# A change to a kernel

A Trainium2 kernel in Tile. Each change is traced through the code before it is run; then its result is given, and at the end why.

## The reference

~~~python
import numpy as np
import jax
import jax.numpy as jnp
def _softmax(x, axis=-1):
    return jax.nn.softmax(x, axis=axis)
def _gelu(x):
    return jax.nn.gelu(x, approximate=True)
def _silu(x):
    return jax.nn.silu(x)
def _sigmoid(x):
    return jax.nn.sigmoid(x)
def _layernorm(x, axis=-1, eps=1e-05):
    m = jnp.mean(x, axis=axis, keepdims=True)
    v = jnp.var(x, axis=axis, keepdims=True)
    return (x - m) / jnp.sqrt(v + eps)
def _scatter_add(tgt, idx, src, axis=0):
    return tgt.at[idx].add(src)
def _segment_sum(src, seg, n):
    return jax.ops.segment_sum(src, seg, n)
kernel_name = 'mk_gnn_preln_d2_gnn_r8_844b83'
def setup_inputs(seed: int=0):
    np.random.seed(seed)
    _w = jnp.asarray
    def _rec_inputs():
        import jax
        import jax.numpy as jnp
        _gk = jax.random.key(seed)
        x = -0.0002117 + 1 * jax.random.normal(jax.random.fold_in(_gk, 1), (6250, 512), jnp.float32)
        src = jax.random.randint(jax.random.fold_in(_gk, 2), (100000,), 0, 6250, jnp.int32)
        dst = jnp.minimum((6250 * jax.random.uniform(jax.random.fold_in(_gk, 3), (100000,)) ** 2.0).astype(jnp.int32), 49999)
        _o = jnp.argsort(dst, stable=True)
        src = src[_o]
        dst = dst[_o]
        edge_attr_8 = jax.random.uniform(jax.random.fold_in(_gk, 13), (100000, 8), jnp.float32, 0.0, 1)
        return (x, src, dst, edge_attr_8)
    x, src, dst, edge_attr_8 = _rec_inputs()
    def _L0_gnn_setup():
        import jax, jax.numpy as jnp
        import numpy as np
        N = 6250
        E = 100000
        IN_DIM = 512
        OUT_DIM = 64
        NUM_HEADS = 8
        NEG_SLOPE = 0.2
        key = jax.random.key(seed)
        ks = jax.random.split(key, 8)
        feat = jax.random.normal(ks[0], (N, IN_DIM), dtype=jnp.float32)
        dist = jax.random.uniform(ks[1], (E, NUM_HEADS), dtype=jnp.float32)
        src = jax.random.randint(ks[2], (E,), 0, N, dtype=jnp.int32)
        dst = jax.random.randint(ks[3], (E,), 0, N, dtype=jnp.int32)
        W = jax.random.normal(ks[4], (NUM_HEADS * OUT_DIM, IN_DIM), dtype=jnp.float32) / np.sqrt(IN_DIM)
        b = jax.random.normal(ks[5], (NUM_HEADS * OUT_DIM,), dtype=jnp.float32) * 0.01
        w_att_src = jax.random.normal(ks[6], (NUM_HEADS, OUT_DIM), dtype=jnp.float32)
        w_att_dst = jax.random.normal(ks[7], (NUM_HEADS, OUT_DIM), dtype=jnp.float32)
        return {'feat': feat, 'dist': dist, 'src': src, 'dst': dst, 'W': W, 'b': b, 'w_att_src': w_att_src, 'w_att_dst': w_att_dst}
    _L0_gnn_all = _L0_gnn_setup()
    _L0_gnn_in = {k: v for k, v in _L0_gnn_all.items() if k in ('W', 'b', 'w_att_src', 'w_att_dst')}
    del _L0_gnn_all
    def _L1_gnn_setup():
        import jax, jax.numpy as jnp
        import numpy as np
        N_NODES = 1250
        N_EDGES = 20000
        IN_DIM = 512
        OUT_DIM = 512
        LN_EPS = 1e-05
        key = jax.random.key(seed)
        k_x, k_src, k_ws, k_wn = jax.random.split(key, 4)
        x = jax.random.normal(k_x, (N_NODES, IN_DIM), dtype=jnp.float32)
        edge_src = jax.random.randint(k_src, (N_EDGES,), 0, N_NODES, dtype=jnp.int32)
        edge_dst = jnp.repeat(jnp.arange(N_NODES, dtype=jnp.int32), N_EDGES // N_NODES)
        deg = jnp.full((N_NODES,), float(N_EDGES // N_NODES), dtype=jnp.float32)
        scale = 1.0 / np.sqrt(IN_DIM)
        W_self = jax.random.normal(k_ws, (OUT_DIM, IN_DIM), dtype=jnp.float32) * scale
        W_neigh = jax.random.normal(k_wn, (OUT_DIM, IN_DIM), dtype=jnp.float32) * scale
        bias = jnp.zeros((OUT_DIM,), dtype=jnp.float32)
        gamma = jnp.ones((OUT_DIM,), dtype=jnp.float32)
        beta = jnp.zeros((OUT_DIM,), dtype=jnp.float32)
        return {'x': x, 'edge_src': edge_src, 'edge_dst': edge_dst, 'deg': deg, 'W_self': W_self, 'W_neigh': W_neigh, 'bias': bias, 'gamma': gamma, 'beta': beta}
    _L1_gnn_all = _L1_gnn_setup()
    _L1_gnn_in = {k: v for k, v in _L1_gnn_all.items() if k in ('W_self', 'W_neigh', 'bias', 'gamma', 'beta')}
    del _L1_gnn_all
    return {'x': x, 'src': src, 'dst': dst, 'edge_attr_8': edge_attr_8, 'L0_gnn_W': _L0_gnn_in['W'], 'L0_gnn_b': _L0_gnn_in['b'], 'L0_gnn_w_att_src': _L0_gnn_in['w_att_src'], 'L0_gnn_w_att_dst': _L0_gnn_in['w_att_dst'], 'L1_gnn_W_self': _L1_gnn_in['W_self'], 'L1_gnn_W_neigh': _L1_gnn_in['W_neigh'], 'L1_gnn_bias': _L1_gnn_in['bias'], 'L1_gnn_gamma': _L1_gnn_in['gamma'], 'L1_gnn_beta': _L1_gnn_in['beta']}
def reference(x, src, dst, edge_attr_8, L0_gnn_W, L0_gnn_b, L0_gnn_w_att_src, L0_gnn_w_att_dst, L1_gnn_W_self, L1_gnn_W_neigh, L1_gnn_bias, L1_gnn_gamma, L1_gnn_beta):
    import jax
    import jax.numpy as jnp
    def _L0_gnn_ref(feat, dist, src, dst, W, b, w_att_src, w_att_dst):
        import jax, jax.numpy as jnp
        import numpy as np
        N = 6250
        E = 100000
        IN_DIM = 512
        OUT_DIM = 64
        NUM_HEADS = 8
        NEG_SLOPE = 0.2
        h = jax.nn.leaky_relu(feat @ W.T + b, negative_slope=NEG_SLOPE)
        h = h.reshape(N, NUM_HEADS, OUT_DIM)
        e_src = jnp.sum(h * w_att_src, axis=-1)
        e_dst = jnp.sum(h * w_att_dst, axis=-1)
        e = jax.nn.leaky_relu(e_src[src] + e_dst[dst], negative_slope=NEG_SLOPE)
        m = jax.ops.segment_max(e, dst, num_segments=N)
        ex = jnp.exp(e - m[dst])
        s = jax.ops.segment_sum(ex, dst, num_segments=N)
        a = ex / s[dst] * dist
        msg = h[src] * a[:, :, None]
        out = jax.ops.segment_sum(msg, dst, num_segments=N)
        return out.reshape(N, NUM_HEADS * OUT_DIM)
    def _L1_gnn_ref(x, edge_src, edge_dst, deg, W_self, W_neigh, bias, gamma, beta):
        import jax, jax.numpy as jnp
        import numpy as np
        N_NODES = 1250
        N_EDGES = 20000
        IN_DIM = 512
        OUT_DIM = 512
        LN_EPS = 1e-05
        n = x.shape[0]
        h_self = jnp.einsum('nd,od->no', x, W_self)
        neigh_sum = jax.ops.segment_sum(x[edge_src], edge_dst, num_segments=n)
        neigh_mean = neigh_sum / jnp.maximum(deg, 1.0)[:, None]
        h_neigh = jnp.einsum('nd,od->no', neigh_mean, W_neigh)
        h = h_self + h_neigh + bias
        mu = jnp.mean(h, axis=-1, keepdims=True)
        var = jnp.mean(jnp.square(h - mu), axis=-1, keepdims=True)
        h = (h - mu) * jax.lax.rsqrt(var + LN_EPS)
        return h * gamma + beta
    deg = jnp.maximum(jax.ops.segment_sum(jnp.ones(dst.shape, jnp.float32), dst, num_segments=6250), 1.0)
    h = jnp.maximum(_layernorm(x, axis=-1), 0.0)
    x = x + _L0_gnn_ref(h, edge_attr_8, src, dst, L0_gnn_W, L0_gnn_b, L0_gnn_w_att_src, L0_gnn_w_att_dst)
    h = jnp.maximum(_layernorm(x, axis=-1), 0.0)
    x = x + _L1_gnn_ref(h, src, dst, deg, L1_gnn_W_self, L1_gnn_W_neigh, L1_gnn_bias, L1_gnn_gamma, L1_gnn_beta)
    return x
_drawn_inputs = setup_inputs
def setup_inputs(seed=0):
    import zlib
    import numpy as np
    out = dict(_drawn_inputs(seed))
    spreads = {'L1_gnn_bias': (0.0, 0.1), 'L1_gnn_gamma': (1.0, 0.2), 'L1_gnn_beta': (0.0, 0.1)}
    factors = {'L0_gnn_b': 8.0}
    for name, (base, spread) in spreads.items():
        noise = np.random.default_rng([zlib.crc32(name.encode()), seed]).standard_normal(out[name].shape)
        drawn = base * np.exp(spread * noise) if base else spread * noise
        out[name] = jnp.asarray(drawn.astype(out[name].dtype))
    for name, factor in factors.items():
        out[name] = (out[name] * factor).astype(out[name].dtype)
    return out
~~~

## The kernel

This version passes the check below. Parts that the changes do not touch are left out, as marked.

~~~python
from contextlib import ExitStack
import concourse.bass as bass
import concourse.tile as tile
from concourse import mybir
from concourse.bass import ds
from concourse._compat import with_exitstack
FT = mybir.dt.float32
FR = mybir.dt.float32r
I32 = mybir.dt.int32
AF = mybir.ActivationFunctionType
OP = mybir.AluOpType
AX = mybir.AxisListType
N, D, E, H = 6250, 512, 100000, 8
NT = 49
NP = 57 * 128
# ... lines 16 to 20 left out
NW = 66
# ... lines 22 to 33 left out
AW = 521
# ... lines 35 to 39 left out
def gnn_kernel(ctx, tc, x, srcp, dstp, attrp, wt0, b0, wsrc, wdst, wts, wtn, bias1, gamma1, beta1, out):
    nc = tc.nc
    V, A, G, S, P = nc.vector, nc.scalar, nc.gpsimd, nc.sync, nc.tensor
# ... lines 43 to 50 left out
    acc1_d = dram("acc1_d", [NP, D])
# ... lines 52 to 55 left out
    def bank(tag, bufs=1):
        if tag == "m":
            m_[0] ^= 1
            tag, bufs = ("b", "f")[m_[0]], 1
        return ps.tile([128, 512], FT, name="ps_" + tag, tag=tag, bufs=bufs)
    w_ = [0]
    def bank_w():
        w_[0] = (w_[0] + 1) % 3
        return bank("c") if w_[0] == 2 else bank("w", 2)
    def step(gen):
        return next(gen, None)
    pro = ExitStack()
    wp = pro.enter_context(tc.tile_pool(name="wp", bufs=1))
    A.preload_act_table_set("natural_log_exp_and_others")
# ... lines 70 to 87 left out
    for i in range(2):
        t_ = con.tile([128, H + 1], FT, name=f"rhsf{i}")
        V.tensor_copy(t_, diag)
        rhsf.append(t_)
    exs = []
    for i in range(2):
        t_ = con.tile([128, T, NQ, H + 1], FT, name=f"ex{i}")
        V.memset(t_, 1.0)
        exs.append(t_)
    edb = []
    for i in range(6):
        t_ = con.tile([128, NQ * H], FT, name=f"edb{i}")
        G.memset(t_, 0.0)
        edb.append(t_)
# ... lines 102 to 104 left out
    def pad_rows():
# ... lines 106 to 108 left out
        for acc, w in ((acc0_d, AW), (acc1_d, D)):
# ... lines 110 to 114 left out
    ones2 = con.tile([2, 128], FR, name="ones2")
    V.tensor_copy(ones2, ones[0:2, :])
    def load_rows(tmp, src, eng=A):
        b2 = tmp.tile([128, D], FT, name="tmp_b")[0:2]
        eng.dma_start(b2, bass.AP(tensor=src.tensor, offset=src.offset, ap=[[0, 2], [1, D]]))
        return b2
    def split_rows(keep, tmp, b2, name, eng=V):
        hi = tmp.tile([128, D], FR, name="tmp_hi")[0:2]
        eng.tensor_copy(hi, b2)
        lo = tmp.tile([128, D], FT, name="tmp_lo")[0:2]
        eng.tensor_tensor(out=lo, in0=b2, in1=hi.bitcast(FT), op=OP.subtract)
        eng.tensor_scalar(b2, hi.bitcast(FT), ident[0:2, 0:1], None, op0=OP.mult)
        rows = keep.tile([2, D], FR, name=name + "_rows")
        eng.tensor_scalar(lo, lo, ident[0:2, 1:2], None, op0=OP.mult)
        eng.tensor_tensor(out=rows, in0=lo, in1=b2, op=OP.add)
        return rows
    def load_weight(tmp, w, name, eng=A):
# ... lines 132 to 135 left out
    def split_weight(keep, raw, name, engs=(V, V, V, V)):
        hi = keep.tile([128, 4, D], FR, name=name + "_whi")
        lo = keep.tile([128, 4, D], FR, name=name + "_wlo")
        for k in range(4):
            A.activation(hi[:, k], raw[:, k], AF.Copy)
            engs[k].tensor_tensor(out=lo[:, k], in0=raw[:, k], in1=hi[:, k].bitcast(FT), op=OP.subtract)
        return hi, lo
    def rstd_of(pool, var, width, name, dest=None, n=None):
# ... lines 144 to 147 left out
        A.activation(y, v, AF.Ln)
        A.activation(y, y, AF.Exp, scale=-0.5)
# ... lines 150 to 172 left out
    dpool = pro.enter_context(tc.tile_pool(name="dpool", bufs=2))
    tmp = pro.enter_context(tc.tile_pool(name="tmp", bufs=1))
    sizes = [1, 3, 3, 2] + [5] * 8
    first = [sum(sizes[:g]) for g in range(len(sizes))]
    where = [(g, i) for g, n in enumerate(sizes) for i in range(n)]
# ... lines 178 to 189 left out
    for i, w in enumerate((wsrc, wdst)):
# ... lines 191 to 208 left out
    def i_convert():
        A.activation(dnf, dn, AF.Copy)
        yield
        A.activation(dpf, dp, AF.Copy)
# ... lines 213 to 228 left out
    def i_starts():
        yield
        yield
        p = bank("s")
# ... lines 233 to 240 left out
    def i_load():
        for q in range(NQ):
            sreg[q] = 0 if q == 0 else S.value_load(sint[0:1, q:q + 1], min_val=0, max_val=E)
            for t_, src, o in ((sn, srcp, 0), (dnn, dstp, 1), (dpp, dstp, 0)):
                S.dma_start(t_[:, q], src[ds(sreg[q] + o, ES)].rearrange("(f p e) -> p f e", p=98, e=128))
# ... lines 246 to 262 left out
    def i_float():
        for a_, b_ in ((dnnf, dnn), (snf, sn), (dppf, dpp)):
            for q in range(0, NQ, 2):
                A.activation(a_[:, q:q + 2], b_[:, q:q + 2], AF.Copy)
                yield
    dstt = ip.tile([128, NQ, NL], FT, name="dstt")
    def i_turn(srcs, dest, f):
        p = bank("z")
# ... lines 271 to 273 left out
        A.activation(dest[:, :, f * 98:f * 98 + 98], pv, AF.Copy)
# ... lines 275 to 305 left out
    def i_spread():
        for row, dest in ((br, bbs), (dfr, dfb)):
            p = bank("z")
# ... lines 309 to 380 left out
    def i_slot2():
        p = bank("s")
# ... lines 383 to 390 left out
        p2 = bank("z")
# ... lines 392 to 400 left out
    def i_slot3():
        p = bank("s")
# ... lines 403 to 419 left out
        p2 = bank("z")
# ... lines 421 to 478 left out
    def stats(t):
# ... lines 480 to 484 left out
        if by_act(t):
            junk = dpool.tile([128, D], FT, name="junk_a", bufs=1)
            A.activation(junk, xg[g][:, i], AF.Copy, scale=-1.0 / D, accum_out=av[:, i, 0:1])
            A.activation(junk, xg[g][:, i], AF.Square, bias=av[:, i, 0:1], accum_out=av[:, i, 1:2])
# ... lines 489 to 492 left out
        if i == n - 1:
            work.append(scales(g))
# ... lines 495 to 503 left out
    def product(pt, hi, lo, whi_, wlo_, last, stop=False):
        for k in range(4):
            for a_, w_ in ((hi, whi_), (hi, wlo_), (lo, whi_)):
                P.matmul(pt, a_[:, k], w_[:, k], start=not last[0], stop=stop and k == 3 and w_ is whi_ and a_ is lo)
                last[0] = True
    def norm(t):
        g, i = where[t]
        st["hn", t] = hn = dpool.tile([128, D], FT, name="hn")
        A.activation(hn, xg[g][:, i], AF.Identity, scale=rsg[g][:, i:i + 1], bias=nbg[g][:, i:i + 1])
    def turn(t):
        hn = st.pop(("hn", t))
        pt = bank("tb"[t % 2])
        for k in range(4):
            P.transpose(pt[:, k * 128:k * 128 + 128], hn[:, k * 128:k * 128 + 128], ident)
        hi = dpool.tile([128, 4, 128], FR, name="hi", bufs=4)
        A.activation(hi.rearrange("p k n -> p (k n)"), pt, AF.Relu)
        lo = dpool.tile([128, 4, 128], FR, name="lo", bufs=4)
        V.scalar_tensor_tensor(lo.rearrange("p k n -> p (k n)"), pt, 0.0, hi.rearrange("p k n -> p (k n)").bitcast(FT),
                               op0=OP.max, op1=OP.subtract)
        st["hl", t] = (hi, lo)
    def multiply(t):
        hi, lo = st.pop(("hl", t))
        pm = bank_w()
        last = [False]
        product(pm, hi, lo, whi, wlo, last)
        P.matmul(pm, ones2, brow0, start=False, stop=True)
        st["pm", t] = pm
    def mult(t):
        pm = st.pop(("pm", t))
        raw = dpool.tile([128, D], FT, name="raw")
        A.activation(raw, pm, AF.Copy)
# ... lines 535 to 544 left out
    def run(gen):
        for _ in gen:
            pass
# ... lines 548 to 576 left out
    for t in range(NT):
# ... lines 578 to 598 left out
        if t > 5:
            step(pads)
        if 1 <= t < NT - 3:
            step(tb)
        if t % 2 and 30 <= t < NT - 3:
            step(tb)
# ... lines 605 to 610 left out
    cb = bank("c")
# ... lines 612 to 620 left out
    lp = lay0.enter_context(tc.tile_pool(name="lp", bufs=2))
    GT, ES_, OHs, OHTs, PEN, AT, ZP, E_, PB, ET, MF, MR, NX, EX, AA, WS, WC, CS, FP, FD, RS, F9, SA, AP_ = ({} for _ in range(24))
# ... lines 623 to 637 left out
    def attr_turn(k, h):
        c, kk = divmod(k, CH)
        if kk == CH - 3 + h // 4 and (k < 0 or (c + 1) * CH < NW):
# ... lines 641 to 646 left out
            AP_[h] = pv = bank("sf"[(k - 1) % 2])[:, 0:4 * NQ * nt].rearrange("p (h t) -> p h t", h=4)
# ... lines 648 to 651 left out
    def attr_copy(k, h):
        if h in AP_:
            pv = AP_.pop(h)
            A.activation(AT[k // CH + 1][:, h:h + 4, 0:pv.shape[2]], pv, AF.Copy)
# ... lines 656 to 667 left out
    def onehot(k, bufs=5):
# ... lines 669 to 679 left out
    def carry_sel(k, dt=FT):
# ... lines 681 to 683 left out
    def front_turn(k, p):
        if p == 0:
            OHTs[k] = lp.tile([128, 2, T * 128], FT, name="oht")
        FP[k, p] = pt = bank("t")
        for j in range(njof(k)):
            P.transpose(pt[:, j * 128:j * 128 + 128], OHs[k][:, p, j].rearrange("e b n -> e (b n)"), ident)
    def front_copy(k, p):
        n = njof(k) * 128
        A.activation(OHTs[k][:, p, 0:n], FP.pop((k, p))[:, 0:n], AF.Copy)
    def front_dst(k):
        n = njof(k) * 128
        oht = OHTs.pop(k)
        ZP[k] = z = bank("z")
# ... lines 697 to 703 left out
    def soft_pick(k):
        nj = njof(k)
        ES_[k] = es = lp.tile([128, T, NQ * H], FT, name="es")
        A.activation(es[:, 0:nj].rearrange("p j (q h) -> p j q h", q=NQ),
                     GT[k][:, :, 0:nj, D:RW].rearrange("p q j h -> p j q h"), AF.Copy)
    def soft_copy(k):
        n = njof(k) * 128
        E_[k] = e = lp.tile([NQ * H, T * 128], FT, name="e")
        A.activation(e[:, 0:n], ZP[k][0:NQ * H, 0:n], AF.Copy)
# ... lines 713 to 729 left out
    def soft_turn(k, i):
        if i == 0:
            PB[k] = bank("b")
        pb = PB[k][:, 0:2 * T * NQ * H].rearrange("p (i j c) -> p i j c", i=2, j=T)
        src = (E_, MR)[i][k]
        for j in range(njof(k)):
            P.transpose(pb[:, i, j], src[:, j * 128:j * 128 + 128], ident[0:NQ * H, 0:NQ * H])
    def soft_back(k):
        ET[k] = t_ = lp.tile([128, 2, T * NQ * H], FT, name="et")
        w = njof(k) * NQ * H
        A.activation(t_[:, :, 0:w], PB[k][:, 0:2 * T * NQ * H].rearrange("p (i w) -> p i w", i=2)[:, :, 0:w], AF.Copy)
# ... lines 741 to 749 left out
    def soft_exp(k):
# ... lines 751 to 753 left out
        A.activation(ex[:, 0:nj, :, 0:H], e[:, 0:nj], AF.Exp)
# ... lines 755 to 765 left out
    def fac_leaky(k):
        FD[k] = fd = lp.tile([NQ * H, 4], FT, name="fd")
        for i, c in enumerate((MR[k - 1][:, T * 128 - 1:T * 128], MR[k][:, 0:1])):
# ... lines 769 to 772 left out
    def fac_exp(k):
        A.activation(FD[k][:, 3:4], FD[k][:, 2:3], AF.Exp)
# ... lines 775 to 779 left out
    def fac_spread(k):
        FP[k] = pv = bank("b")[:, 0:32].rearrange("p (a c) -> p a c", a=2)[:, :, 0:H + 1]
# ... lines 782 to 792 left out
    def rescale(k):
        f9 = F9.pop(k)
        WC[k] = wc = lp.tile([128, 2, AW], FT, name="wc", bufs=1)
        ws = WS[k - 1]
        V.tensor_tensor(out=wc[:, :, 0:D].rearrange("p a (h d) -> p a h d", h=H),
                        in0=ws[:, :, 0:D].rearrange("p a (h d) -> p a h d", h=H),
                        in1=f9[:, :, 0:H].unsqueeze(3).to_broadcast([128, 2, H, D // H]), op=OP.mult)
        V.tensor_tensor(out=wc[:, :, D:AW], in0=ws[:, :, D:AW], in1=f9[:, :, 0:H + 1], op=OP.mult)
    BK, SV, A2 = {}, {}, {}
# ... lines 802 to 814 left out
    def message_act(k, p, i):
# ... lines 816 to 818 left out
        elif njof(k) == T:
            q2, h0 = divmod(4 * i, H)
            for h in range(h0, h0 + 4):
                x_ = GT[k][:, 2 * p + q2, T - 1, h * 64:h * 64 + 64]
                A.activation(x_, x_, AF.Copy, scale=A2[k][:, T - 1, 2 * p + q2, h:h + 1])
    def add_up(k, p, j):
# ... lines 825 to 827 left out
        if j == 0:
            BK[p] = bank("w", 2)
            if p == 0:
                SV[k] = bank("sf"[k % 2])[:, 0:32].rearrange("p (a c) -> p a c", a=2)[:, :, 0:H + 1]
        w, sv = BK[p], SV[k]
# ... lines 833 to 839 left out
    def finish(k, p):
        w, sv = BK.pop(p), SV[k]
        if k:
            c = WC[k] if k < KR else WS[k - 1]
            P.matmul(w, CS[k][:, p], c[:, p, 0:D], start=False, stop=True, skip_group_check=True)
            P.matmul(sv[:, p], CS[k][:, p], c[:, p, D:AW], start=False, stop=True, skip_group_check=True)
        BK[k, p] = w
        if p:
            GT.pop(k)
    def evac(k, p):
        w, sv = BK.pop((k, p)), SV[k]
        if p == 0:
            WS[k] = lp.tile([128, 2, AW], FT, name="ws")
        A.activation(WS[k][:, p, 0:D], w, AF.Copy)
        if p:
            A.activation(WS[k][:, :, D:AW], sv, AF.Copy)
            for d_ in (OHs, EX, AA, A2, SV, WC, CS):
                d_.pop(k, None)
            WS.pop(k - 2, None)
    acc_st = {}
    def store(k, p, acc, width):
        for q2 in range(2):
            q = 2 * p + q2
            if k % GRP[q] == GRP[q] - 1 or k == NW - 1:
                i_ = S.dma_start(acc[ds(base(k, q), M), :], WS[k][64 * q2:64 * q2 + 64, p, 0:width])
                for qq in range(q):
                    if (k, qq) in acc_st:
                        tc.declare_no_dep(i_.ins, acc_st[k, qq].ins, reason="rows of another stream")
                acc_st[k, q] = i_
                S.nop()
            if k + 5 < NW:
                base(k + 5, q)
    late0, late1, DONE = [], [], []
    def apart(i_, s, others):
        if s in LATE:
            for o in others:
                tc.declare_no_dep(i_.ins, o.ins, reason="rows of another slot")
            others.append(i_)
            S.nop()
    def slot_load(s, r=None):
        if r is None:
            r = S.value_load(tab[0:1, s:s + 1], min_val=0, max_val=NP - 128)
        sa = lp.tile([128, AW], FT, name="sa0")
        S.dma_start(sa, acc0_d[ds(r, 128), :])
        sx = lp.tile([128, D], FT, name="sx", bufs=3) if s + 1 != LATE[0] else keep[:, LATES]
        S.dma_start(sx, x[ds(r, 128), :])
        SA[s] = (r, sa, sx)
    def residual(s, sa, sx, engs=(V, V)):
        sa3 = sa[:, 0:D].rearrange("p (h d) -> p h d", h=H)
# ... lines 889 to 894 left out
        engs[1].tensor_tensor(out=sx, in0=sx, in1=sa[:, 0:D], op=OP.add)
        yield
    def slot_run(s, engs=(V, V)):
        r, sa, sx = SA.pop(s)
        V.tensor_scalar(slc[:, s, 0:H + 1], sa[:, D:AW], 1.0, None, op0=OP.max)
# ... lines 900 to 902 left out
        yield from residual(s, sa, sx, engs)
# ... lines 904 to 912 left out
        A.activation(sx, sx, AF.Relu, scale=y, bias=slc[:, s, 10:11])
        if s + 1 == LATE[0]:
            DONE.append((r, sx))
        else:
            S.dma_start(h1_d[ds(r, 128), :], sx)
    def none():
        return iter(())
# ... lines 920 to 923 left out
    def when(k, f, *a):
        if 0 <= k < NW:
            f(k, *a)
    def later(f, end=NW):
        return lambda k, *a: f(k, *a) if 0 < k < end else None
    def evac1(k):
        evac(k, 1)
        for p in range(2):
            store(k, p, acc0_d, AW)
# ... lines 933 to 937 left out
    LATE = list(range(NS - LATES, NS))
    STEPS = dict(
        FT0=(3, front_turn, 0), FT0c=(3, front_copy, 0), FT1=(2, front_turn, 1), FT1c=(2, front_copy, 1),
        FD=(2, front_dst), EC=(2, soft_pick), SS=(2, soft_src), EZ=(2, soft_copy), SCF=(2, max_before), NX=(2, max_ahead),
# ... lines 942 to 949 left out
        EV0=(0, evac0), EV1=(-1, evac1), OH=(3, onehot), CS=(0, later(carry_sel)))
# ... lines 951 to 959 left out
    last = none()
    ROW = {}
    for k in range(-4, NW + 1):
        sl_ = slot_run(slot(k - 3)) if slot(k - 3) is not None and slot(k - 3) not in LATE else none()
        c, kk = divmod(k, CH)
        when(k + 4, load_edges)
# ... lines 966 to 969 left out
        for name in ORDER:
            if name[0:2] == "AT":
                (attr_copy if name[3:] else attr_turn)(k, 4 * int(name[2]))
            elif name == "S":
                step(sl_)
            elif name == "L":
                step(last)
            else:
                d, f, *a = STEPS[name]
                when(k + d, f, *a)
# ... lines 980 to 982 left out
        last = sl_
        if k >= -1:
            when(k + NB, gather)
    run(last)
# ... lines 987 to 991 left out
                for q2 in range(2):
                    c = k * T + j
                    G.indirect_dma_start(out=g_[:, q2, j, :], out_offset=None, in_=h1_d[0:NT * 128, :],
                                         in_offset=bass.IndirectOffsetOnAxis(ap=idx[:, 2 * p + q2, c:c + 1], axis=0))
    lay1 = ExitStack()
    wp1 = ctx.enter_context(tc.tile_pool(name="wp1", bufs=1))
    g1 = lay1.enter_context(tc.tile_pool(name="gp1", bufs=5))
    own1 = wp1.tile([128, LATES, D], FT, name="own1")
    small = lay1.enter_context(tc.tile_pool(name="small1", bufs=5))
    with tc.tile_pool(name="tmp1", bufs=len(LATE)) as lp, tc.tile_pool(name="raw1", bufs=1) as tmp:
        for i, s_ in enumerate(LATE):
            sa = lp.tile([128, AW], FT, name="sa0")
            S.dma_start(sa, acc0_d[ds(ROW[s_], 128), :])
            SA[s_] = (ROW[s_], sa, keep[:, i])
        for r, hs in DONE:
            S.dma_start(h1_d[ds(r, 128), :], hs)
        DONE.clear()
        raws = [load_weight(tmp, w, n_, S) for w, n_ in ((wts, "ws1"), (wtn, "wn1"))]
        b1_2 = load_rows(tmp, bias1, S)
        gb = wp1.tile([128, 2, D], FT, name="gb")
        for i, v in enumerate((gamma1, beta1)):
            S.dma_start(gb[:, i], bass.AP(tensor=v.tensor, offset=v.offset, ap=[[0, 128], [1, D]]))
        LT = [dict(s=s_) for s_ in LATE]
        def late(f, i):
            if 0 <= i < LATES:
                f(LT[i], i)
        def late_ones(v, i):
            c = slc[:, v["s"], 0:H + 1]
            V.tensor_scalar(c, SA[v["s"]][1][:, D:AW], 1.0, None, op0=OP.max)
            V.reciprocal(c, c)
        def late_mult(v, i):
            _, sa, sx = SA[v["s"]]
            if i % 3 == 2:
                for h in range(H):
                    c = slice(h * 64, h * 64 + 64)
                    A.activation(sa[:, c], sa[:, c], AF.Copy, scale=slc[:, v["s"], h:h + 1])
            else:
                step(residual(v["s"], sa, sx, (G, G)))
        def late_add(v, i):
            _, sa, sx = SA[v["s"]]
            (V if i in (0, 1, 3, 6) else G).tensor_tensor(out=sx, in0=sx, in1=sa[:, 0:D], op=OP.add)
        def late_stats(v):
            s6 = lp.tile([128, 6], FT, name="s6_0")
            V.bn_stats(s6, SA[v["s"]][2])
            yield True
            v["mv"] = lp.tile([128, 2], FT, name="mv_0")
            V.bn_aggr(v["mv"], s6)
            yield True
            v["gen"] = rstd_of(lp, v["mv"][:, 1:2], 1, "s0", slc[:, v["s"], 9:10])
            step(v["gen"])
            yield True
        def late_root(v, i):
            step(v["gen"])
        def late_newton(v):
            for _ in v["gen"]:
                yield True
            c = slc[:, v["s"]]
            V.scalar_tensor_tensor(c[:, 10:11], v["mv"][:, 0:1], -1.0, c[:, 9:10], op0=OP.mult, op1=OP.mult)
            yield True
        def late_relu(v, i):
            r, sa, sx = SA.pop(v["s"])
            c = slc[:, v["s"]]
            A.activation(sa[:, 0:D], sx, AF.Relu, scale=c[:, 9:10], bias=c[:, 10:11])
            apart(S.dma_start(h1_d[ds(r, 128), :], sa[:, 0:D]), v["s"], late0)
        for i in range(-3, LATES + 2):
            late(late_ones, i + 3)
            for j in (i + 2, i + 3):
                if (j == i + 2) == (j % 3 != 2):
                    late(late_mult, j)
            late(late_add, i)
            a, b = (f(LT[j]) if 0 <= j < LATES else none() for f, j in ((late_stats, i), (late_newton, i - 1)))
            while step(a) or step(b):
                step(b)
            late(late_root, i)
            late(late_relu, i - 1)
        for k in range(3):
            gather1(k)
        wsh, wsl = split_weight(wp1, raws[0], "ws1")
        wnh, wnl = split_weight(wp1, raws[1], "wn1")
        rows1 = split_rows(wp1, tmp, b1_2, "b1")
# ... lines 1072 to 1082 stand in the diff
    def finish1(k, p):
        w = BK.pop(p)
# ... lines 1085 to 1097 stand in the diff
        lo = lp.tile([128, D], FR, name=f"clo{p}", bufs=1)
        V.tensor_copy(hi, WS[k][:, p])
        V.tensor_tensor(out=lo, in0=WS[k][:, p], in1=hi.bitcast(FT), op=OP.subtract)
        HL[k, p] = (hi, lo)
    def slot1_load(s, r=None):
        if r is None:
            r = S.value_load(tab[0:1, s:s + 1], min_val=0, max_val=NP - 128)
        s0 = lp.tile([128, D], FT, name="s0_1")
        S.dma_start(s0, acc0_d[ds(r, 128), 0:D])
        sx = lp.tile([128, D], FT, name="sx1", bufs=4)
        S.dma_start(sx, x[ds(r, 128), :])
        SA[s] = (r, s0, sx)
    OWN = {}
    def own_load(s):
        r = S.value_load(tab[0:1, s:s + 1], min_val=0, max_val=NP - 128)
        hs = lp.tile([128, D], FT, name="hs")
        S.dma_start(hs, h1_d[ds(r, 128), :])
        SA[s] = (r, hs)
    def own_place(s):
        n = s - LATE[0]
# ... lines 1118 to 1140 stand in the diff
    def slot1_pre(s):
        r, s0, sx = SA.pop(s)
        yield from residual(s, s0, sx)
        if s in OWN:
            SA[s] = (r, None, sx)
            yield
            return
        hs = lp.tile([128, D], FT, name="hs")
        A.activation(hs, sx, AF.Relu, scale=slc[:, s, 9:10], bias=slc[:, s, 10:11])
        SA[s] = (r, hs, sx)
        yield
    def slot1_sums(s):
        r, hs, sx = SA.pop(s)
        sa = lp.tile([128, D], FT, name="sa")
        S.dma_start(sa, acc1_d[ds(r, 128), :])
        SA[s] = (r, hs, sx, sa)
    def slot1_mean(s):
        sa = SA[s][3]
        if s not in OWN:
# ... lines 1160 to 1171 stand in the diff
            product(pm, *parts[0], wsh, wsl, last)
        yield
        product(pm, *parts[-1], wnh, wnl, last, s in OWN)
        if s not in OWN:
            P.matmul(pm, ones2, rows1, start=False, stop=True)
        yield
        if s in OWN:
            o = lp.tile([128, D], FT, name="o1")
            V.scalar_tensor_tensor(o, pm, slc[:, s, 8:9], OWN[s], op0=OP.mult, op1=OP.add)
            pm = o
        s6 = lp.tile([128, 6], FT, name="s6_1")
        V.bn_stats(s6, pm)
        yield
        mv = lp.tile([128, 2], FT, name="mv_1")
        V.bn_aggr(mv, s6)
        yield
        y = yield from rstd_of(lp, mv[:, 1:2], 1, "s1")
        nb = lp.tile([128, 1], FT, name="nb1")
        V.scalar_tensor_tensor(nb, mv[:, 0:1], -1.0, y, op0=OP.mult, op1=OP.mult)
        yield
        o = pm if s in OWN else lp.tile([128, D], FT, name="o1")
        A.activation(o, pm, AF.Identity, scale=y, bias=nb)
        eng = G if LATE[0] - 2 <= s < LATE[0] else V
        eng.tensor_tensor(out=sx, in0=sx, in1=gb[:, 1], op=OP.add)
        yield
        eng.tensor_tensor(out=o, in0=o, in1=gb[:, 0], op=OP.mult)
        eng.tensor_tensor(out=o, in0=o, in1=sx, op=OP.add)
        DONE.append((r, o))
        yield
    def put_out():
        for r, o in DONE:
            S.dma_start(out[ds(r, 128), :], o)
        DONE.clear()
    NLATE = len(LATE)
    LT = {}
    PIECES = []
    def piece():
        if not PIECES:
            t_ = g1.tile([128, 2, T, D], FT, name="g")
            PIECES.extend(t_[:, j // T, j % T] for j in range(2 * T))
        return PIECES.pop(0)
    def late_sums(i):
        s = LATE[i]
        r = S.value_load(tab[0:1, s:s + 1], min_val=0, max_val=NP - 128)
        y, sx = piece(), keep[:, i]
        S.dma_start(y, acc1_d[ds(r, 128), :])
        LT[i] = dict(s=s, r=r, y=y, sx=sx)
    def late_beta(i):
        G.tensor_tensor(out=LT[i]["sx"], in0=LT[i]["sx"], in1=gb[:, 1], op=OP.add)
    def late_turn(i):
        v = LT[i]
        v["hi"], v["lo"] = parts_of(i % 2)
        v["pt"] = pt = bank("tz"[i % 2])
        for k in range(4):
            P.transpose(pt[:, k * 128:k * 128 + 128], v["y"][:, k * 128:k * 128 + 128], ident)
        A.activation(v["hi"].rearrange("p k n -> p (k n)"), pt, AF.Copy)
    def late_low(i):
        v = LT[i]
        V.tensor_tensor(out=v["lo"].rearrange("p k n -> p (k n)"), in0=v["pt"],
                        in1=v["hi"].rearrange("p k n -> p (k n)").bitcast(FT), op=OP.subtract)
    def late_product(i):
        v = LT[i]
        v["pm"] = bank("w", 2)
        product(v["pm"], v["hi"], v["lo"], wnh, wnl, [False], True)
    def late_stats(i):
        if not 0 <= i < NLATE:
            return
        v = LT[i]
        V.scalar_tensor_tensor(v["y"], v["pm"], slc[:, v["s"], 8:9], OWN[v["s"]], op0=OP.mult, op1=OP.add)
        yield True
        s6 = small.tile([128, 6], FT, name="s6_1")
        V.bn_stats(s6, v["y"])
        yield True
        v["mv"] = mv = small.tile([128, 2], FT, name="mv_1")
        V.bn_aggr(mv, s6)
        v["rs"] = small.tile([128, 1], FT, name="rs1")
        v["gen"] = rstd_of(small, mv[:, 1:2], 1, "s1", v["rs"])
        yield True
        step(v["gen"])
        yield True
    def late_root(i):
        step(LT[i]["gen"])
    def late_newton(i):
        if not 0 <= i < NLATE:
            return
        v = LT[i]
        for _ in v["gen"]:
            yield True
        nb = small.tile([128, 1], FT, name="nb1")
        V.scalar_tensor_tensor(nb, v["mv"][:, 0:1], -1.0, v["rs"], op0=OP.mult, op1=OP.mult)
        v["nb"] = nb
        yield True
    def late_norm(i):
        v = LT[i]
        A.activation(v["y"], v["y"], AF.Identity, scale=v["rs"], bias=v["nb"])
    def late_end(i):
        v = LT.pop(i)
        (V if i == NLATE - 1 else G).tensor_tensor(out=v["y"], in0=v["y"], in1=gb[:, 0], op=OP.mult)
        (V if i > 2 else G).tensor_tensor(out=v["y"], in0=v["y"], in1=v["sx"], op=OP.add)
        apart(S.dma_start(out[ds(v["r"], 128), :], v["y"]), v["s"], late1)
    def late(f, i):
        if 0 <= i < NLATE:
            f(i)
    breg.clear()
    for k in range(5):
        for q in range(NQ):
            base(k, q)
    def at(w, f):
        if slot(w) is not None:
            return f(slot(w))
        return none()
    free = [k for k in range(1, NW) if slot(k - 2) is None]
# ... lines 1284 to 1347 stand in the diff
    for i in range(NLATE):
        late_beta(i)
    for i in range(-1, NLATE + 4):
        late(late_turn, i + 1)
        late(late_norm, i - 4)
        late(late_low, i + 1)
        late(late_product, i)
        late(late_root, i - 2)
        if i < 1:
            for _ in range(2 if i < 0 else 9):
                step(last)
        if i < 2:
            for _ in range(0 if i < 0 else 9 if i < 1 else 9):
                step(sl_)
        if i == 1:
            put_out()
        a, b = late_stats(i - 1), late_newton(i - 3)
        while step(a) or step(b):
            step(b)
        late(late_end, i - 4)
    lay1.close()
    order.close()
    lp = ctx.enter_context(tc.tile_pool(name="lp2", bufs=2))
    fv = nc.values_load(flag[0:1, 0:1], min_val=0, max_val=1)
    with tc.If(fv > 0):
        NE = -(-E // 128)
        mx_d = dram("mx_d", [NT * 128, H])
        rows = lp.tile([128, AW], FT, name="grow", bufs=1)
        V.memset(rows, 0.0)
        low = lp.tile([128, H], FT, name="glow", bufs=1)
        V.memset(low, -BIG)
        with tc.For_i(0, NT * 128, 128) as r:
            S.dma_start(acc0_d[ds(r, 128), :], rows)
            S.dma_start(acc1_d[ds(r, 128), :], rows[:, 0:D])
            S.dma_start(mx_d[ds(r, 128), :], low)
        def fetch(dest, table, ix):
            G.indirect_dma_start(out=dest, out_offset=None, in_=table,
                                 in_offset=bass.IndirectOffsetOnAxis(ap=ix, axis=0))
        def put(table, ix, src):
            G.indirect_dma_start(out=table, out_offset=bass.IndirectOffsetOnAxis(ap=ix, axis=0), in_=src, in_offset=None)
        def ends(r):
            ix = lp.tile([128, 2], I32, name="gix")
            S.dma_start(ix[:, 0:1], srcp[ds(r, 128)].rearrange("(p o) -> p o", o=1), allow_slow_non_contiguous=True)
            S.dma_start(ix[:, 1:2], dstp[ds(r + 1, 128)].rearrange("(p o) -> p o", o=1), allow_slow_non_contiguous=True)
            V.tensor_scalar(ix[:, 1:2], ix[:, 1:2], NT * 128 - 1, None, op0=OP.min)
            df = lp.tile([128, 1], FT, name="gdf")
            V.tensor_copy(df, ix[:, 1:2])
            pt = bank("t")
            P.transpose(pt[:, 0:128], df.to_broadcast([128, 128]), ident)
            eq = lp.tile([128, 128], FT, name="geq")
            V.tensor_scalar(eq, pt[:, 0:128], df, None, op0=OP.is_equal)
            return ix, eq
        def logit(ix):
            hg = lp.tile([128, RW], FT, name="ghg")
            fetch(hg, h0_d, ix[:, 0:1])
            e = lp.tile([128, H], FT, name="ge")
            fetch(e, ed_d, ix[:, 1:2])
            V.tensor_tensor(out=e, in0=e, in1=hg[:, D:RW], op=OP.add)
            V.scalar_tensor_tensor(e, e, 0.2, e, op0=OP.mult, op1=OP.max)
            return hg, e
        def add_rows(acc, ix, eq, src, width):
            cur = lp.tile([128, AW], FT, name="gcur")
            fetch(cur[:, 0:width], acc, ix[:, 1:2])
            w = bank("w", 2)
            P.matmul(w, eq, src[:, 0:D], start=True, stop=True)
            V.tensor_tensor(out=cur[:, 0:D], in0=cur[:, 0:D], in1=w, op=OP.add)
            if width > D:
                w2 = bank("s")
                P.matmul(w2[:, 0:width - D], eq, src[:, D:width], start=True, stop=True)
                V.tensor_tensor(out=cur[:, D:width], in0=cur[:, D:width], in1=w2[:, 0:width - D], op=OP.add)
            put(acc, ix[:, 1:2], cur[:, 0:width])
        with tc.For_i(0, NE * 128, 128) as r:
            ix, eq = ends(r)
            hg, e = logit(ix)
            pen = lp.tile([128, 128], FT, name="gpen")
            V.tensor_scalar(pen, eq, BIG, -BIG, op0=OP.mult, op1=OP.add)
            mh = lp.tile([128, H], FT, name="gmh")
            et = lp.tile([128, 128], FT, name="get")
            for h in range(H):
                pz = bank("z")
# ... lines 1428 to 1434 left out
        with tc.For_i(0, NE * 128, 128) as r:
            ix, eq = ends(r)
# ... lines 1437 to 1441 left out
            A.activation(ms_[:, D:D + H], e, AF.Exp)
# ... lines 1443 to 1450 left out
        with tc.For_i(0, NT * 128, 128) as r:
            slot_load(NS, r)
            run(slot_run(NS))
        with tc.For_i(0, NE * 128, 128) as r:
            ix, eq = ends(r)
            hg = lp.tile([128, D], FT, name="ghh")
            fetch(hg, h1_d, ix[:, 0:1])
            add_rows(acc1_d, ix, eq, hg, D)
        with tc.For_i(0, NT * 128, 128) as r:
            slot_load(NS, r)
            run(slot_run(NS))
            slot1_load(NS, r)
            run(slot1_pre(NS))
            slot1_sums(NS)
            slot1_mean(NS)
            run(slot1_run(NS))
            put_out()
_INS = ["x", "srcp", "dstp", "attrp", "wt0", "b0", "wsrc", "wdst", "wts", "wtn", "bias1", "gamma1", "beta1"]
def layout(x, src, dst, edge_attr_8, L0_gnn_W, L0_gnn_b, L0_gnn_w_att_src, L0_gnn_w_att_dst, L1_gnn_W_self,
# ... lines 1470 to 1472 left out
    src, dst = np.asarray(src), np.asarray(dst)
    return dict(
        x=np.pad(np.asarray(x), ((0, NP - N), (0, 0))),
        srcp=np.pad(src, (0, PADE - E)),
# ... lines 1477 to 1493 left out
~~~

## The check

Each version is built for the chip and then run in the instruction-level simulator with its race detector on. The run must end, and the outputs must be finite and agree with the reference within bounds. A version can fail by a data race, a semaphore race, a deadlock, NaN or inf, wrong values, a read of memory that it has not written, or a refusal by the build. The simulator fills memory that was never written with NaN and refuses most reads of bytes that still belong to an earlier tile. Tile gives a tile its slot at its first write; tiles of one tag take their slots in the order in which the code first writes them, while other ready work may be reordered; a deadlock over slots is found when the kernel is built. The race detector takes semaphore waits and drains, with what follows from them, as order. Queue order serves between TensorE's matmuls and transposes, except in the row-tile case below; on another engine it does not order a compute instruction's write after an earlier compute instruction's read, whatever the distance. It also counts as data races, when nothing orders them, two engines on one PSUM bank and 32-partition quadrant, reads included; two matmuls from different row tiles of one tiling mode into one bank and quadrant; and two Pool instructions in which different Q7 cores both read or both write the same 16 partitions, the cores being counted from each operand's start partition. A wait on an engine's compute instruction covers its earlier compute instructions. Most reads of SBUF or PSUM bytes last written under another tensor's name are refused, padding included.

## Change 1, to the kernel above

~~~diff
--- before.py
+++ after.py
@@ -1072,11 +1072,15 @@
     lp = lay1.enter_context(tc.tile_pool(name="lp1", bufs=2))
     WS.clear()
     HL = {}
+    s_ = [0]
+    def bank_s():
+        s_[0] = (s_[0] + 1) % 3
+        return bank("s") if s_[0] == 0 else bank("w", 2)
     def add_up1(k, p, j):
         if j >= njof(k):
             return
         if j == 0:
-            BK[p] = bank("w", 2)
+            BK[p] = bank_s()
         for q2 in range(2):
             P.matmul(BK[p][64 * q2:64 * q2 + 64, :], OHs[k][:, p, j, q2], GT[k, p][:, q2, j, :], start=(j == 0),
                      stop=False, skip_group_check=True)
@@ -1085,13 +1089,17 @@
         if k:
             for part in HL.pop((k - 1, p)):
                 P.matmul(w, CS[k][:, p], part, start=False, stop=True, skip_group_check=True)
-        if p == 0:
-            WS[k] = lp.tile([128, 2, D], FT, name="ws")
-        A.activation(WS[k][:, p], w, AF.Copy)
+        BK[k, p] = w
         GT.pop((k, p))
         if p:
             OHs.pop(k)
             CS.pop(k, None)
+    def evac1_(k, p):
+        if p == 0:
+            WS[k] = lp.tile([128, 2, D], FT, name="ws")
+        A.activation(WS[k][:, p], BK.pop((k, p)), AF.Copy)
+        store(k, p, acc1_d, D)
+        if p:
             WS.pop(k - 2, None)
     def carry_split(k, p):
         hi = lp.tile([128, D], FR, name=f"chi{p}", bufs=1)
@@ -1118,23 +1126,28 @@
         return own1[:, n] if n >= 0 else keep[:, LATES] if n == -1 else attrs[:, (n + 3) * D:(n + 4) * D]
     def own_run(s):
         r, hs = SA.pop(s)
+        pt = turn_on(hs, "t")
+        yield
+        yield
         hi, lo = parts_of(0)
-        turned(hs, "t", hi, lo)
-        yield
+        halves(pt, hi, lo)
         yield
         pm = bank("m", 2)
         product(pm, hi, lo, wsh, wsl, [False])
         P.matmul(pm, ones2, rows1, start=False, stop=True)
         yield
+        yield
         OWN[s] = own = own_place(s)
         A.activation(own, pm, AF.Copy)
         yield
     def parts_of(i):
         return [lp.tile([128, 4, 128], FR, name=f"{n_}{i}", bufs=1) for n_ in ("hi", "lo")]
-    def turned(src, tag, hi, lo):
+    def turn_on(src, tag):
         pt = bank(tag)
         for k in range(4):
             P.transpose(pt[:, k * 128:k * 128 + 128], src[:, k * 128:k * 128 + 128], ident)
+        return pt
+    def halves(pt, hi, lo):
         A.activation(hi.rearrange("p k n -> p (k n)"), pt, AF.Copy)
         V.tensor_tensor(out=lo.rearrange("p k n -> p (k n)"), in0=pt, in1=hi.rearrange("p k n -> p (k n)").bitcast(FT),
                         op=OP.subtract)
@@ -1160,12 +1173,15 @@
             A.activation(sa, sa, AF.Copy, scale=slc[:, s, 8:9])
     def slot1_run(s):
         r, hs, sx, sa = SA.pop(s)
-        parts = []
-        for i, (src, tag) in enumerate(((hs, "t"), (sa, "z"))):
+        pts, parts = [], []
+        for src, tag in ((hs, "t"), (sa, "z")):
             if src is not None:
-                parts.append(parts_of(i))
-                turned(src, tag, *parts[-1])
+                pts.append(turn_on(src, tag))
             yield
+        for i, pt in enumerate(pts):
+            parts.append(parts_of(i))
+            halves(pt, *parts[-1])
+        yield
         pm = bank("m", 2)
         last = [False]
         if s not in OWN:
@@ -1284,64 +1300,69 @@
     own_at = dict(zip(free, [*LATE, *range(NS - LATES - 3, NS - LATES)]))
     def early(w, f):
         return at(w, f) if slot(w) not in LATE else none()
-    last = none()
+    last, ends = none(), none()
     for k in range(-1, NW - 1):
         if k + 1 in own_at:
             own_load(own_at[k + 1])
-        early(k - 1, slot1_sums)
         early(k, slot1_load)
         sl_ = own_run(own_at[k]) if k in own_at else early(k - 2, slot1_run)
         pre = early(k, slot1_pre)
+        when(k - 1, evac1_, 0)
+        early(k - 2, slot1_mean)
+        step(sl_)
         when(k, add_up1, 0, 0)
+        step(ends)
+        when(k - 1, carry_split, 0)
         step(last)
-        if k > 0:
-            carry_split(k - 1, 1)
+        step(ends)
         when(k, add_up1, 0, 1)
+        step(ends)
+        when(k + 1, onehot, 3)
+        step(ends)
         step(last)
+        step(ends)
         when(k, add_up1, 0, 2)
+        step(ends)
         when(k, finish1, 0)
-        when(k, store, 0, acc1_d, D)
+        step(sl_)
+        run(ends)
+        put_out()
+        when(k - 1, evac1_, 1)
+        early(k - 1, slot1_sums)
+        when(k, add_up1, 1, 0)
+        when(k - 1, carry_split, 1)
+        when(k + 1, carry_sel, FR)
+        when(k, add_up1, 1, 1)
+        when(k, add_up1, 1, 2)
+        step(sl_)
+        run(pre)
+        when(k, finish1, 1)
         step(last)
-        step(last)
-        when(k, add_up1, 1, 0)
-        step(last)
-        step(sl_)
-        when(k + 1, onehot, 3)
-        step(last)
-        step(last)
-        when(k, add_up1, 1, 1)
-        when(k, carry_split, 0)
-        step(last)
-        step(sl_)
-        step(last)
-        when(k, add_up1, 1, 2)
-        step(last)
-        when(k, finish1, 1)
-        when(k, store, 1, acc1_d, D)
-        when(k + 1, carry_sel, FR)
-        run(last)
-        put_out()
-        early(k - 1, slot1_mean)
-        run(pre)
-        last = sl_
+        last, ends = sl_, last
         if k >= 0:
             when(k + 3, gather1)
-    carry_split(NW - 2, 1)
     k = NW - 1
+    sl_ = early(k - 2, slot1_run)
+    evac1_(k - 1, 0)
+    carry_split(k - 1, 0)
+    evac1_(k - 1, 1)
     early(k - 1, slot1_sums)
-    sl_ = early(k - 2, slot1_run)
+    early(k - 2, slot1_mean)
+    carry_split(k - 1, 1)
     for p in range(2):
         for j in range(T):
             add_up1(k, p, j)
         finish1(k, p)
-        store(k, p, acc1_d, D)
+        evac1_(k, p)
     for i in range(NLATE):
         late_sums(i)
+    step(sl_)
     step(last)
     step(sl_)
     step(last)
     step(sl_)
-    step(last)
+    run(ends)
+    put_out()
     step(last)
     step(sl_)
     step(sl_)
~~~

### Trace

1. Hunks in order.
 - Hunk 1 adds `bank_s`, cycling tags "w","w","s", and uses it in `add_up1`.
 - Hunk 2 takes evacuation out of `finish1`. The bank is parked in `BK[k, p]`, and `evac1_` makes `WS[k]`, copies, stores and pops.
 - Hunk 3 splits `turned` into `turn_on` (PE, bank "t" or "z") and `halves` (ACT, DVE). `own_run` gets more yields.
 - Hunk 4 makes `slot1_run` turn both operands and then write `parts_of(i)` with `i` counted over `pts`, adding one yield.
 - Hunk 5 reschedules the loop with a third stage, `ends`, and rewrites the tail.

2. PSUM banks for the sums. `s_` starts at 0, so (0,0) takes w, (0,1) takes w, (1,0) takes s, (1,1) takes w again.
 - In trip k, `when(k - 1, evac1_, 0)` precedes `add_up1(k,0,0)`, and `evac1_(k-1,1)` precedes `add_up1(k,1,0)`. At most two sums are live, such as (k-1,1) and (k,0).
 - At (1,1) the reused w bank was (0,0), evacuated at the start of trip 1. At (2,0) the bank is that of (0,1), evacuated midway through trip 1.
 - Bank "s" has one buffer, and (1,0) is evacuated at the start of trip 2, before (2,1) takes it. No sum needs a bank whose reader comes later.

3. Is the carry ready? `finish1(k, p)` pops `HL[(k-1, p)]`.
 - Trip 0: `when(-1, ...)` does nothing and `finish1(0,·)` skips the carry.
 - Trip 1: `evac1_(0,0)`, `carry_split(0,0)`, `finish1(1,0)`, then `evac1_(0,1)`, `carry_split(0,1)`, `finish1(1,1)`.
 - Trip 64 splits 63. The tail at k=65 evacuates and splits 64 for both p before `finish1(65, p)`. Every key exists when popped.
 - `chi{p}` and `clo{p}` have one buffer. The next split comes after the `finish1` that read the old pair. `WS[k-1]` keeps its two readers, split and store, ahead of `evac1_(k,0)`.

4. Stores against `slot1_sums`. It reads `acc1_d` for `slot(k-1)` and formerly ran at the start of trip k, after `store(k-1,1)`. Now `evac1_(k-1,1)` stores just before it, so the same windows are written. `store` still takes p=0 before p=1, so the `acc_st[k, qq]` entries it meets are those of this layer. The prefetch `base(k + 5, q)` keeps its distance from the store.

5. `SA` tuples. For slot w, trip w loads and runs `slot1_pre` (three fields). Trip w+1 runs `slot1_sums` (four). Trip w+2 runs `slot1_mean`, reading `SA[s][3]`, and then the first `step(sl_)`, which pops. The call to `early(k - 2, slot1_run)` stands before the mean but only builds a generator. For the tail, `slot(63)` had its sums in trip 64, and its mean comes before `step(sl_)`.

6. Generator stages for slot w. Trip w+2 gives three steps: turn "t", turn "z", halves. Trip w+3 gives three: self product, neighbour product, `bn_stats`. Trip w+4 finishes in `run(ends)`.
 - `hi0`, `lo0` have one buffer. Products at the first two `step(last)` precede the next slot's third `step(sl_)`.
 - `pm` lives from trip w+3 to trip w+4, and `bank("m")` alternates b and f; the third allocation, in w+5, follows `run(ends)` of w+4.
 - A slot in `OWN` has one entry in `pts` and uses `parts_of(0)`, which is `parts[-1]` for the neighbour product. It was written by `halves` and is legal.
 - `own_run` steps: turn, empty, halves; product, empty, copy to `OWN`. It reads `pm` before its bank returns.

7. `hs`, two buffers. `own_load` in trip k occurs only if `slot(k-1)` is None, so the live ones are one of own k or slot k-2, plus the new one. The older is read at the first `step(sl_)`, before `slot1_pre` of slot k writes a third. `sa` is read at the second step, before the next `slot1_sums`.

8. `sx1`, `bufs=4`. The tile of slot w is written in trip w and last read in `run(ends)` of trip w+4, but `slot1_load` of trip w+4 stands before that. With five consecutive slots a fifth load finds four live tiles. Does that close a cycle? The load waits for the adds of slot w. Those need `pm`, `y`, `gb` and `o1`, none of which comes from the waiting load, and the tags they take (`mv_1`, `nb1`, `o1`) are taken earlier in order by slot w itself. The last accessor is the DVE or Pool add, not the store on S. So the load is only late. No cycle is seen.

9. Engine conflicts. In `halves`, ACT and DVE both read `pt`, yet DVE also reads `hi`, which ACT writes, so they are ordered by data; the Trainium skill's PSUM page counts two engines on one bank as a collision even for reads, and this dependency keeps them apart. The bank of `BK[k, p]` is read by ACT alone after the last matmul. `add_up1` outputs at partitions 0 and 64 are column tiles, with the full contraction, so no row-tile pair arises.

10. `carry_sel(k+1)` now comes before `finish1(k,1)`. It formerly ran after `OHs.pop(k)`, so it does not need `OHs[k]`; `CS[k]` and `CS[k+1]` are separate entries. Its body is left out. `ends` is rebound later by `def ends(r)`, after its last use as a generator; `s_` is read only in `bank_s`, and the loop variable `s_` comes earlier.

11. Tail counts. `sl_` gets five steps against four before, matching its added yield, then 18 as before. `last` has three loop steps plus three, then 2 + 9 = 11. After six it has done `bn_stats`. It needs one step for `bn_aggr`, Y for `rstd_of`, then three: Y + 4 must be at most 11, so Y at most 7. Most of `rstd_of` is left out; its visible part is Ln and Exp, with a short Newton part after. `late_stats`, `late_root` and `late_newton` suggest two yields plus a few more. This margin shrank by one but no printed line exceeds it. `run(ends)` and `put_out` flush the third generator; the remaining ones are written by `put_out` at `i == 1`.

12. Late section. `late_turn(0)` takes `parts_of(0)` and bank "t" after the tail product of `sl_` was issued; `late_product` uses w after `evac1_(65, p)`. SBUF tags do not grow.

13. Weighing. The riskiest new access is the fifth `sx1` load; it is closed by the independent adds of slot w. Next is the unseen yield count of step 11. Nothing printed fails, so the forecast is that the version passes, with a small remainder for a slot deadlock.

Verdict before the run: it passes the check (chance of passing: 76 in 100).

### Result

The version passed the check. It also gave the right result on a Trainium2 chip.

## Why change 1 passed

A near version produced NaN or inf:

~~~text
NonfiniteError: acc1_d has 5120 nan elements, 7.8125%
~~~

From that version to this one:

~~~diff
--- before.py
+++ after.py
@@ -1305,9 +1305,9 @@
         if k + 1 in own_at:
             own_load(own_at[k + 1])
-        early(k - 1, slot1_sums)
         early(k, slot1_load)
         sl_ = own_run(own_at[k]) if k in own_at else early(k - 2, slot1_run)
         pre = early(k, slot1_pre)
         when(k - 1, evac1_, 0)
+        early(k - 2, slot1_mean)
         step(sl_)
         when(k, add_up1, 0, 0)
@@ -1329,9 +1329,9 @@
         put_out()
         when(k - 1, evac1_, 1)
+        early(k - 1, slot1_sums)
         when(k, add_up1, 1, 0)
         when(k - 1, carry_split, 1)
         when(k + 1, carry_sel, FR)
         when(k, add_up1, 1, 1)
-        early(k - 1, slot1_mean)
         when(k, add_up1, 1, 2)
         step(sl_)
@@ -1343,9 +1343,10 @@
             when(k + 3, gather1)
     k = NW - 1
-    early(k - 1, slot1_sums)
     sl_ = early(k - 2, slot1_run)
     evac1_(k - 1, 0)
     carry_split(k - 1, 0)
     evac1_(k - 1, 1)
+    early(k - 1, slot1_sums)
+    early(k - 2, slot1_mean)
     carry_split(k - 1, 1)
     for p in range(2):
~~~

In this version `finish1` no longer evacuates. Window k-1 reaches `acc1_d` one trip later, through `store(k, p, acc1_d, D)` inside `evac1_`. The exposed reader is `S.dma_start(sa, acc1_d[ds(r, 128), :])` in `slot1_sums`. In trip k it reads the 128 rows of `slot(k - 1)`, so both stores of window k-1 must come first in the code.

They do: `when(k - 1, evac1_, 0)`, `when(k - 1, evac1_, 1)`, then `early(k - 1, slot1_sums)`. The tail keeps the same order, and `slot1_mean` moves to w+2, one trip after its sums.

The near version left `early(k - 1, slot1_sums)` at the head of the trip and of the tail, ahead of those stores. Tile takes dependencies from the order in which the code issues accesses, so the earlier read had no later store to wait for. The message fits one such read: 128 × 512 = 65536 elements, and 5120 of them (7.8125%) are 10 rows of 512, likely rows that only window k-1 stores. The message does not name the slot. The deciding rule comes from the code's order, with the message confirming unwritten rows. In the older kernel, `when(k, store, 1, acc1_d, D)` ran in trip k-1, which protected the read at the head of trip k.

The trace in hindsight. The forecast was right. Step 4 decided it: "Now `evac1_(k-1,1)` stores just before it". Step 13 ranked the `sx1` load above that read.

A false statement, in step 8: "(`mv_1`, `nb1`, `o1`) are taken earlier in order by slot w itself". `mv_1` and `nb1` are first written from `step(ends)` and `run(ends)` in trip w+4, after `early(k, slot1_load)`; so is `o1` for a slot outside `OWN`. They belong to other tags and are written on DVE or ACT, not on S, so the late load does not block them.

Steps 10 and 11 rested on left-out lines: the body of `carry_sel` and the yields of `rstd_of`. The pass settles that the build finds no slot deadlock and that 11 steps were enough to finish `last`.

To carry over. When a change delays a store to DRAM by a loop trip, find every load of those rows, in the loop and in its tail, and check that each still follows the store in the order of the code.
